# Convolution with two images per matmul on part of each lot, a re-laid weight buffer WS, and a burst schedule for the weight chunks

A Trainium2 kernel in raw Bass, reviewed for correctness before it was run.

## The reference

~~~python
import numpy as np
import jax
import jax.numpy as jnp
def _softmax(x, axis=-1):
    return jax.nn.softmax(x, axis=axis)
def _gelu(x):
    return jax.nn.gelu(x, approximate=True)
def _silu(x):
    return jax.nn.silu(x)
def _sigmoid(x):
    return jax.nn.sigmoid(x)
def _layernorm(x, axis=-1, eps=1e-05):
    m = jnp.mean(x, axis=axis, keepdims=True)
    v = jnp.var(x, axis=axis, keepdims=True)
    return (x - m) / jnp.sqrt(v + eps)
def _scatter_add(tgt, idx, src, axis=0):
    return tgt.at[idx].add(src)
def _segment_sum(src, seg, n):
    return jax.ops.segment_sum(src, seg, n)
kernel_name = 'mk_conv_preact_d1_conv_nchw64_r2_faa51e'
def setup_inputs(seed: int=0):
    np.random.seed(seed)
    _w = jnp.asarray
    def _rec_inputs():
        import jax
        import jax.numpy as jnp
        _gk = jax.random.key(seed)
        x = 7.22e-05 + 1 * jax.random.normal(jax.random.fold_in(_gk, 1), (32, 32, 32, 32), jnp.float32)
        return x
    x = _rec_inputs()
    def _L0_conv_setup():
        import jax, jax.numpy as jnp
        import numpy as np
        PS = 8
        E = 8
        def patchify(x, ps):
            B, C, h, w = x.shape
            nv, nh = (h // ps, w // ps)
            xp = jnp.pad(x, ((0, 0), (0, 0), (1, 1), (1, 1)))
            k = ps + 2
            iv = jnp.arange(nv)[:, None] * ps + jnp.arange(k)[None, :]
            ih = jnp.arange(nh)[:, None] * ps + jnp.arange(k)[None, :]
            win = xp[:, :, iv[:, None, :, None], ih[None, :, None, :]]
            return win.reshape(B * nv * nh, C, k, k)
        def unpatchify(y, h, w, ps):
            y = y[:, :, 1:-1, 1:-1]
            nv, nh = (h // ps, w // ps)
            C = y.shape[1]
            p = y.reshape(-1, C, nv * nh, ps * ps)
            B = p.shape[0]
            p = p.transpose(0, 1, 3, 2)
            p = p.reshape(B, C, ps, ps, nv, nh)
            p = p.transpose(0, 1, 4, 2, 5, 3)
            return p.reshape(B, C, h, w)
        key = jax.random.key(seed)
        k1, k2, k3 = jax.random.split(key, 3)
        C = 32
        x = jax.random.normal(k1, (32, C, 32, 32), dtype=jnp.float32)
        Wg = jax.random.normal(k2, (C, E), dtype=jnp.float32) * 0.05
        bg = jnp.zeros((E,), dtype=jnp.float32)
        Wexp = jax.random.normal(k3, (E, C, C, 3, 3), dtype=jnp.float32) * 0.05
        bexp = jnp.zeros((E, C), dtype=jnp.float32)
        return {'x': x, 'Wg': Wg, 'bg': bg, 'Wexp': Wexp, 'bexp': bexp}
    _L0_conv_all = _L0_conv_setup()
    _L0_conv_in = {k: v for k, v in _L0_conv_all.items() if k in ('Wg', 'bg', 'Wexp', 'bexp')}
    del _L0_conv_all
    return {'x': x, 'L0_conv_Wg': _L0_conv_in['Wg'], 'L0_conv_bg': _L0_conv_in['bg'], 'L0_conv_Wexp': _L0_conv_in['Wexp'], 'L0_conv_bexp': _L0_conv_in['bexp']}
def reference(x, L0_conv_Wg, L0_conv_bg, L0_conv_Wexp, L0_conv_bexp):
    import jax
    import jax.numpy as jnp
    def _L0_conv_ref(x, Wg, bg, Wexp, bexp):
        import jax, jax.numpy as jnp
        import numpy as np
        PS = 8
        E = 8
        def patchify(x, ps):
            B, C, h, w = x.shape
            nv, nh = (h // ps, w // ps)
            xp = jnp.pad(x, ((0, 0), (0, 0), (1, 1), (1, 1)))
            k = ps + 2
            iv = jnp.arange(nv)[:, None] * ps + jnp.arange(k)[None, :]
            ih = jnp.arange(nh)[:, None] * ps + jnp.arange(k)[None, :]
            win = xp[:, :, iv[:, None, :, None], ih[None, :, None, :]]
            return win.reshape(B * nv * nh, C, k, k)
        def unpatchify(y, h, w, ps):
            y = y[:, :, 1:-1, 1:-1]
            nv, nh = (h // ps, w // ps)
            C = y.shape[1]
            p = y.reshape(-1, C, nv * nh, ps * ps)
            B = p.shape[0]
            p = p.transpose(0, 1, 3, 2)
            p = p.reshape(B, C, ps, ps, nv, nh)
            p = p.transpose(0, 1, 4, 2, 5, 3)
            return p.reshape(B, C, h, w)
        B, C, H, W = x.shape
        v_pad = PS - H % PS
        h_pad = PS - W % PS
        x = jnp.pad(x, ((0, 0), (0, 0), (0, v_pad), (0, h_pad)))
        h, w = (x.shape[2], x.shape[3])
        patched = patchify(x, PS)
        feat = patched.mean(axis=(2, 3))
        logits = feat @ Wg + bg
        probs = jax.nn.softmax(logits, axis=-1)
        routing = jax.nn.one_hot(jnp.argmax(logits, axis=-1), E, dtype=probs.dtype) * probs
        def expert(w_, b_):
            y = jax.lax.conv_general_dilated(patched, w_, (1, 1), 'SAME', dimension_numbers=('NCHW', 'OIHW', 'NCHW'))
            return jax.nn.relu(y + b_[None, :, None, None])
        outs = jax.vmap(expert)(Wexp, bexp)
        combined = jnp.einsum('ne,encij->ncij', routing, outs)
        y = unpatchify(combined, h, w, PS)
        return y[:, :, :H, :W]
    def _gn(v, G=32, eps=1e-05):
        B_, C_, H_, W_ = v.shape
        g = v.reshape(B_, G, C_ // G, H_, W_)
        m = jnp.mean(g, axis=(2, 3, 4), keepdims=True)
        s = jnp.var(g, axis=(2, 3, 4), keepdims=True)
        return ((g - m) / jnp.sqrt(s + eps)).reshape(v.shape)
    def _ln_c(v, eps=1e-06):
        m = jnp.mean(v, axis=1, keepdims=True)
        s = jnp.var(v, axis=1, keepdims=True)
        return (v - m) / jnp.sqrt(s + eps)
    def _ln_t(v, eps=1e-05):
        m = jnp.mean(v, axis=-1, keepdims=True)
        s = jnp.var(v, axis=-1, keepdims=True)
        return (v - m) / jnp.sqrt(s + eps)
    def _to_tokens(v):
        B_, C_, H_, W_ = v.shape
        return v.reshape(B_, C_, H_ * W_).transpose(0, 2, 1)
    def _from_tokens(t, like):
        B_, C_, H_, W_ = like.shape
        return t.transpose(0, 2, 1).reshape(B_, C_, H_, W_)
    x = x + _L0_conv_ref(_gn(x), L0_conv_Wg, L0_conv_bg, L0_conv_Wexp, L0_conv_bexp)
    return x
_drawn_inputs = setup_inputs
def setup_inputs(seed=0):
    import zlib
    import numpy as np
    out = dict(_drawn_inputs(seed))
    spreads = {'L0_conv_bg': (0.0, 0.1), 'L0_conv_bexp': (0.0, 0.8)}
    factors = {}
    for name, (base, spread) in spreads.items():
        noise = np.random.default_rng([zlib.crc32(name.encode()), seed]).standard_normal(out[name].shape)
        drawn = base * np.exp(spread * noise) if base else spread * noise
        out[name] = jnp.asarray(drawn.astype(out[name].dtype))
    for name, factor in factors.items():
        out[name] = (out[name] * factor).astype(out[name].dtype)
    return out
~~~

## The kernel before

This version passed the check below.

~~~python
from contextlib import ExitStack
import concourse.bass as bass
from concourse import mybir
B, C, H, W = 32, 32, 32, 32
E, TAPS, PS = 8, 3, 8
NB = 5
NP = NB * NB
KEEP = H // PS
GI, GROUPS = 4, B // 4
GN = GI * NP
PIX = PS * PS
WIN = PS + 2
PITCH = NB * PS + 2
KROWS = PS * WIN
KC = TAPS * C + 1
KP = KC + 1
KW = 128
NW = TAPS * C
WG = C // 16
PARTS = 3
LOT, LOTS = NB, NP // NB
CH = 5
CHUNKS = [(t, min(CH, NW - t)) for t in range(0, NW, CH)]
NCH = len(CHUNKS)
NCB = 4
XB = 4
SQ = 32
HALF = H * W // 2
C_ID, C_BG, C_CODE, C_OWNED, C_OWN, C_SPAN, C_END = 0, 64, 72, 200, 400, 656, 912
ROUTING_AT = ({11: "logits", 14: "select"}, {1: "logits", 5: "select"})
CHUNKS_AT = ((15, 16, 17, 18, 19, 20, 21, 22, 23, 24), (6, 8, 10, 12, 14, 16, 17, 19, 21, 22))
EARLY = 2
PART_LOTS = ((0, EARLY), (EARLY, LOTS))
READS = 2 * GI
LATE_AT = {4: 2, 6: 3, 8: 4}
WARM_UP = (8, 4)
FULL_ROWS = KEEP * PS + 1
def group_order(g):
    has_next, steady = g + 1 < GROUPS, min(g, 1)
    chunks = [("chunk", c) for c in range(NCH)] if has_next else []
    order = []
    for n in range(NP):
        order.append(("conv", n))
        if n in ROUTING_AT[steady] and has_next:
            order.append((ROUTING_AT[steady][n],))
        if n in CHUNKS_AT[steady]:
            order += chunks[:2]
            chunks = chunks[2:]
    return order + chunks
def build(nc, x, gates, weights, consts, ones, out):
    fp32, bf16 = mybir.dt.float32, mybir.dt.bfloat16
    ALU, ACT, AX = mybir.AluOpType, mybir.ActivationFunctionType, mybir.AxisListType
    with ExitStack() as ctx:
        def sb(name, shape, dt=fp32):
            return ctx.enter_context(nc.sbuf_tensor(name, shape, dt))
        def bank(name, banks=1):
            return ctx.enter_context(nc.psum_tensor(name, [128, 512 * banks], fp32))
        def sem(name):
            return ctx.enter_context(nc.semaphore(name))
        XG = [sb(f"XG{u}", [128, GN, KROWS]) for u in range(2)]
        WS = [sb(f"WS{u}", [128, NW, GN]) for u in range(2)]
        XT = [sb(f"XT{i}", [128, H * W]) for i in range(XB)]
        XN = sb("XN", [128, PITCH * PITCH])
        WIND = sb("WIND", [128, NP * WIN * WIN])
        YT = sb("YT", [128, 2, NP * C])
        BLK = sb("BLK", [128, H * W])
        WPF = sb("WPF", [128, NW * KP + KW - KP], bf16)
        CONST = sb("CONST", [128, C_END])
        GATE = sb("GATE", [128, 2 * E * NP])
        STATS = sb("STATS", [128, 12])
        MV = sb("MV", [128, 2])
        VAR, LN, ROOT, RSTD, NEWT = (sb(n, [128, 1]) for n in ("VAR", "LN", "ROOT", "RSTD", "NEWT"))
        SUMS = sb("SUMS", [128, NP])
        ROWS = sb("ROWS", [128, PITCH, NB])
        SHARE = sb("SHARE", [128, 2 * E])
        LOGIT, LMINUS, LEXP, LCODE = (sb(n, [128, E]) for n in ("LOGIT", "LMINUS", "LEXP", "LCODE"))
        LMAX, LSUM, LPICK, PROB = (sb(n, [128, 1]) for n in ("LMAX", "LSUM", "LPICK", "PROB"))
        HOT = sb("HOT", [128, 128], bf16)
        HOTT = sb("HOTT", [128, GN], bf16)
        PTWO = sb("PTWO", [128, 2])
        PBM = [sb(f"PBM{i}", [128, KEEP * W]) for i in range(2)]
        def wide(co, kx):
            at = (co * TAPS + kx) * KP
            return WPF[:, at:at + KW]
        IDB = CONST[:].bitcast(bf16)[:, 2 * C_ID:2 * C_ID + 128]
        BG = CONST[0:GN, C_BG:C_BG + E]
        WROW = WG * TAPS * KP
        spare = XG[1][:].rearrange("p n k -> p (n k)")
        W0 = spare[:, 0:WROW]
        WPART = spare[:, 1024:1024 + PARTS * WROW // 2].bitcast(bf16).rearrange("p (t f) -> p t f", t=PARTS)
        conv_bank = [bank(f"conv_bank{i}") for i in range(NCB)]
        chunk_bank = [bank(f"chunk_bank{i}") for i in range(NCB)]
        windows_dram = [nc.dram_tensor(f"windows{u}", (GI * C * NP, WIN * WIN), fp32).ap() for u in range(2)]
        x_loaded = [sem(f"x_loaded{i}") for i in range(XB)]
        w_loaded, const_loaded, gate_loaded = sem("w_loaded"), sem("const_loaded"), sem("gate_loaded")
        half_loaded = [sem(f"half_loaded{h}") for h in range(2)]
        rest_ready, part_ready, wp_loaded = sem("rest_ready"), sem("part_ready"), sem("wp_loaded")
        wind_zeroed, pads_set, wp_zeroed = sem("wind_zeroed"), sem("pads_set"), sem("wp_zeroed")
        ones_set = [sem(f"ones_set{u}") for u in range(2)]
        chain = sem("chain")
        var_ready, ln_done, root_ready = sem("var_ready"), sem("ln_done"), sem("root_ready")
        normalised = sem("normalised")
        strip_ready, windows_written = sem("strip_ready"), sem("windows_written")
        share_ready = sem("share_ready")
        early_filled, late_filled = sem("early_filled"), sem("late_filled")
        part_loaded = [[sem(f"part_loaded{u}_{part}") for part in range(2)] for u in range(2)]
        logits_done = sem("logits_done")
        centred, exp_done = sem("centred"), sem("exp_done")
        onehot_ready, select_done, select_copied = sem("onehot_ready"), sem("select_done"), sem("select_copied")
        prob_ready, prob_done, prob_copied = sem("prob_ready"), sem("prob_done"), sem("prob_copied")
        chunk_done, chunk_copied, chunk_copied_dve = sem("chunk_done"), sem("chunk_copied"), sem("chunk_copied_dve")
        conv_done, lot_turned = sem("conv_done"), sem("lot_turned")
        out_ready, out_stored = sem("out_ready"), sem("out_stored")
        x_rows = x.rearrange("(g b) c h w -> g (b c) (h w)", b=GI)
        out_rows = out.rearrange("(g b) c h w -> g (b c) (h w)", b=GI)
        def middle_tap(u, lot):
            first, middle, third = (XG[u][ky * C:(ky + 1) * C].rearrange("p (b n) k -> p b n k", b=GI)
                                    [:, :, lot * LOT:(lot + 1) * LOT] for ky in range(TAPS))
            return [(middle[:, :, :, 0:KROWS - WIN], first[:, :, :, WIN:KROWS]),
                    (middle[:, :, :, KROWS - WIN:KROWS], third[:, :, :, KROWS - 2 * WIN:KROWS - WIN])]
        def copied(g, c):
            if g > 0:
                return chunk_copied, NCH // 2 + (g - 1) * NCH + c + 1
            return (chunk_copied_dve if c % 2 else chunk_copied), c // 2 + 1
        def x_arrived(g):
            return x_loaded[g % XB], 32 * (g // XB + (g % XB > 0))
        def writes_done(g):
            return 16 * KEEP * (g + 1)
        def weights_of(g, c):
            t, n = CHUNKS[c]
            return WS[g % 2][0:KC, t:t + n, :], chunk_bank[c % NCB][0:KC, 0:n * GN].rearrange("p (t n) -> p t n", n=GN)
        def window_copies():
            area, row = WIN * WIN, NP * WIN * WIN
            copies = [(bass.AP(WIND, KEEP * area, [[row, 128], [NB * area, KEEP], [WIN, WIN]]),
                       bass.AP(XN, KEEP * PS, [[PITCH * PITCH, 128], [PS * PITCH, KEEP], [PITCH, WIN]])),
                      (bass.AP(WIND, KEEP * NB * area, [[row, 128], [area, NB], [1, WIN]]),
                       bass.AP(XN, KEEP * PS * PITCH, [[PITCH * PITCH, 128], [PS, NB], [1, WIN]]))]
            copies += [(bass.AP(WIND, v * NB * area, [[row, 128], [area, KEEP], [WIN, WIN], [1, WIN]]),
                        bass.AP(XN, v * PS * PITCH, [[PITCH * PITCH, 128], [PS, KEEP], [PITCH, WIN], [1, WIN]]))
                       for v in range(KEEP)]
            return copies
        block = ctx.enter_context(nc.Block())
        @block.sync
        def _(sp):
            def load_x(g):
                for h in range(2):
                    half = slice(h * HALF, (h + 1) * HALF)
                    sp.dma_start(XT[g % XB][:, half], x_rows[g][:, half]
                                 ).then_inc(half_loaded[h] if g == 0 else x_loaded[g % XB], 16)
            def write_strip(g, v):
                u, last = g % 2, NP if v == KEEP - 1 else (v + 1) * NB
                if g > 1 and v == 0:
                    for part in range(2):
                        sp.wait_ge(part_loaded[u][part], 16 * READS * (g // 2))
                sp.wait_ge(strip_ready, g * KEEP + v + 1)
                sp.dma_start(windows_dram[u].rearrange("(p k) w -> p k w", k=NP)[:, v * NB:last, :],
                             WIND[:, v * NB * WIN * WIN:last * WIN * WIN].rearrange("p (k w) -> p k w", w=WIN * WIN)
                             ).then_inc(windows_written, 16)
            def write_windows(g):
                for v in range(KEEP):
                    write_strip(g, v)
            def read_patches(g):
                u = g % 2
                sp.wait_ge(windows_written, writes_done(g))
                for part, (lo, hi) in enumerate(PART_LOTS):
                    if g > 1:
                        sp.wait_ge(conv_done, LOTS * (g - 2) + hi)
                    for b in range(GI):
                        some = slice(b * NP + lo * LOT, b * NP + hi * LOT)
                        for ky in (0, 2):
                            sp.dma_start(XG[u][ky * C:(ky + 1) * C, some],
                                         windows_dram[u].rearrange("(n j) w -> j n w", j=C)
                                         [:, some, ky * WIN:ky * WIN + KROWS]
                                         ).then_inc(part_loaded[u][part], 16)
            def stores(g):
                for q in range(2):
                    sp.wait_ge(out_ready, g * 2 + q + 1)
                    sp.dma_start(out_rows[g][:, q * HALF:(q + 1) * HALF],
                                 XT[g % XB][:, q * HALF:(q + 1) * HALF]).then_inc(out_stored, 16)
            def spread(part):
                sp.wait_ge(part_ready, part + 1)
                if part == 0:
                    sp.wait_ge(wp_zeroed, 1)
                sp.dma_start(WPF[part * E:(part + 1) * E, 0:NW * KP],
                             WPART[:, part, :]).then_inc(wp_loaded, 16)
            def set_ones(u):
                sp.dma_start(XG[u][TAPS * C:KC].rearrange("p n k -> p (n k)"), ones).then_inc(ones_set[u], 16)
            load_x(0)
            set_ones(0)
            spread(0)
            load_x(1)
            spread(1)
            write_strip(0, 0)
            spread(2)
            for v in range(1, KEEP):
                write_strip(0, v)
            read_patches(0)
            load_x(2)
            write_windows(1)
            sp.wait_ge(wp_loaded, 16 * PARTS)
            set_ones(1)
            read_patches(1)
            load_x(3)
            for g in range(GROUPS):
                if g > 0:
                    stores(g - 1)
                if g > 0 and g + XB - 1 < GROUPS:
                    sp.wait_ge(out_stored, 32 * g)
                    load_x(g + XB - 1)
                if g + 2 < GROUPS:
                    write_windows(g + 2)
                    read_patches(g + 2)
            stores(GROUPS - 1)
            sp.wait_ge(out_stored, 32 * GROUPS)
        @block.gpsimd
        def _(pool):
            nc.gpsimd.memset(WPF[:].bitcast(fp32), 0.0).then_inc(wp_zeroed, 1)
            area = WIN * WIN
            edges = (bass.AP(WIND, KEEP * area, [[NP * area, 128], [NB * area, KEEP], [1, area]]),
                     WIND[:, KEEP * NB * area:NP * area])
            for part in range(PARTS - 1):
                pool.wait_ge(part_ready, part + 1)
                if part == 1:
                    pool.wait_ge(normalised, 1)
                nc.gpsimd.tensor_tensor(W0, W0, WPART[:, part, :], ALU.subtract).then_inc(rest_ready, 1)
                if part == 0:
                    for edge in edges:
                        nc.gpsimd.memset(edge, 0.0).then_inc(wind_zeroed, 1)
            pool.wait_ge(rest_ready, PARTS - 1)
            nc.gpsimd.tensor_copy(WPART[:, PARTS - 1, :], W0).then_inc(part_ready, 1)
        @block.vector
        def _(dve):
            steps = [0]
            def then_next(ins):
                steps[0] += 1
                ins.then_inc(chain, 1)
                dve.wait_ge(chain, steps[0])
            def statistics(g):
                if g > 0:
                    dve.wait_ge(*x_arrived(g))
                for h in range(2):
                    if g == 0:
                        dve.wait_ge(half_loaded[h], 16)
                    last = nc.vector.bn_stats(STATS[:, 6 * h:6 * h + 6], XT[g % XB][:, HALF * h:HALF * (h + 1)])
                then_next(last)
                then_next(nc.vector.bn_aggr(MV[:], STATS[:]))
                nc.vector.tensor_scalar(VAR[:], MV[:, 1:2], 1e-5, None, ALU.add).then_inc(var_ready, 1)
            def deviation(g):
                dve.wait_ge(root_ready, g + 1)
                then_next(nc.vector.scalar_tensor_tensor(NEWT[:], ROOT[:], ROOT[:], VAR[:], ALU.mult, ALU.mult))
                then_next(nc.vector.tensor_scalar(NEWT[:], NEWT[:], -0.5, 1.5, ALU.mult, ALU.add))
                then_next(nc.vector.tensor_tensor(RSTD[:], ROOT[:], NEWT[:], ALU.mult))
            def normalise(g):
                if g > 0:
                    dve.wait_ge(strip_ready, KEEP * g)
                inside = bass.AP(XN, PITCH + 1, [[PITCH * PITCH, 128], [PITCH, H], [1, W]])
                nc.vector.tensor_scalar(inside, XT[g % XB][:].rearrange("p (h w) -> p h w", w=W),
                                        MV[:, 0:1], RSTD[:],
                                        ALU.subtract, ALU.mult).then_inc(normalised, 1)
                dve.wait_ge(normalised, g + 1)
            def windows(g):
                dve.wait_ge(windows_written, writes_done(g - 1))
                copies = window_copies()
                for to, source in copies[:2]:
                    nc.vector.tensor_copy(to, source)
                for to, source in copies[2:]:
                    nc.vector.tensor_copy(to, source).then_inc(strip_ready, 1)
            def sums(g):
                then_next(nc.vector.tensor_reduce(
                    ROWS[:, 0:FULL_ROWS, :],
                    bass.AP(XN, 0, [[PITCH * PITCH, 128], [PITCH, FULL_ROWS], [PS, NB], [1, WIN]]), AX.X, ALU.add))
                then_next(nc.vector.tensor_reduce(
                    SUMS[:].rearrange("p (v h) -> p v h", v=NB),
                    bass.AP(ROWS, 0, [[PITCH * NB, 128], [PS * NB, NB], [1, NB], [NB, WIN]]), AX.X, ALU.add))
                product = BLK[:, 0:2 * E * NP].rearrange("p (e k) -> p e k", k=NP)
                then_next(nc.vector.tensor_tensor(product, bass.AP(SUMS, 0, [[NP, 128], [0, 2 * E], [1, NP]]),
                                                  GATE[:].rearrange("p (e k) -> p e k", k=NP), ALU.mult))
                nc.vector.tensor_reduce(SHARE[:], product, AX.X, ALU.add).then_inc(share_ready, 1)
            def routing(g):
                dve.wait_ge(logits_done, g + 1)
                then_next(nc.vector.scalar_tensor_tensor(LOGIT[0:GN], chunk_bank[0][0:GN, 0:E],
                                                         1.0 / (WIN * WIN), BG, ALU.mult, ALU.add))
                then_next(nc.vector.tensor_reduce(LMAX[0:GN], LOGIT[0:GN], AX.X, ALU.max))
                nc.vector.tensor_scalar(LMINUS[0:GN], LOGIT[0:GN], LMAX[0:GN], None,
                                        ALU.subtract).then_inc(centred, 1)
                dve.wait_ge(centred, g + 1)
                then_next(nc.vector.scalar_tensor_tensor(LCODE[0:GN], LMINUS[0:GN], 0.0,
                                                         CONST[0:GN, C_CODE:C_CODE + E], ALU.is_ge, ALU.mult))
                then_next(nc.vector.tensor_reduce(LPICK[0:GN], LCODE[0:GN], AX.X, ALU.min))
                nc.vector.tensor_scalar(HOT[0:GN], CONST[0:GN, C_CODE:C_CODE + 128], LPICK[0:GN], None, ALU.is_equal).then_inc(onehot_ready, 1)
                dve.wait_ge(exp_done, g + 1)
                nc.vector.reciprocal(PROB[0:GN], LSUM[0:GN]).then_inc(prob_ready, 1)
            def selection(g):
                dve.wait_ge(select_done, g + 1)
                nc.vector.tensor_copy(HOTT[:], chunk_bank[1][:, 0:GN]).then_inc(select_copied, 1)
            def probabilities(g):
                dve.wait_ge(prob_done, g + 1)
                nc.vector.tensor_copy(PTWO[:], chunk_bank[3][:, 0:2]).then_inc(prob_copied, 1)
            def prob_map(g):
                dve.wait_ge(prob_copied, g + 1)
                span = [CONST[:, C_SPAN + KEEP * W * i:C_SPAN + KEEP * W * (i + 1)] for i in range(2)]
                then_next(nc.vector.tensor_scalar(PBM[g % 2][:], span[0], PTWO[:, 0:1], None, ALU.mult))
                then_next(nc.vector.scalar_tensor_tensor(PBM[g % 2][:], span[1], PTWO[:, 1:2], PBM[g % 2][:],
                                                         ALU.mult, ALU.add))
            def early_lots(g):
                u = g % 2
                dve.wait_ge(part_loaded[u][0], 16 * READS * (g // 2 + 1))
                for lot in range(EARLY):
                    for to, source in middle_tap(u, lot):
                        last = nc.vector.tensor_copy(to, source)
                    last.then_inc(early_filled, 1)
            def turn_lot(g, lot):
                at = g * LOTS + lot
                dve.wait_ge(conv_done, at + 1)
                to = bass.AP(YT, lot * LOT * C, [[2 * NP * C, 128], [C, LOT], [NP * C, 2], [1, C]])
                nc.vector.transpose(to, conv_bank[at % NCB][:, 0:LOT * PIX].rearrange("p (n s q) -> p n s q", s=2, q=SQ)
                                    ).then_inc(lot_turned, 1)
            def finish(g):
                dve.wait_ge(lot_turned, (g + 1) * LOTS)
                blocks = bass.AP(YT, 0, [[2 * NP * C, 128], [NB, KEEP], [1, KEEP], [NP * C, 2], [NP, C]])
                then_next(nc.vector.transpose(
                    bass.AP(BLK, 0, [[H * W, 128], [PS * W, KEEP], [PS, KEEP], [W, PS], [1, PS]]), blocks))
                for v in range(KEEP):
                    prob = bass.AP(PBM[g % 2], v * W, [[KEEP * W, 128], [0, PS], [1, W]])
                    strip = BLK[:, v * PS * W:(v + 1) * PS * W].rearrange("p (i h) -> p i h", i=PS)
                    last = nc.vector.scalar_tensor_tensor(strip, strip, 0.0, prob, ALU.max, ALU.mult)
                then_next(last)
                for q in range(2):
                    rows = XT[g % XB][:, q * HALF:(q + 1) * HALF]
                    nc.vector.tensor_tensor(rows, BLK[:, q * HALF:(q + 1) * HALF], rows, ALU.add).then_inc(out_ready, 1)
            def first_chunk(c):
                dve.wait_ge(chunk_done, c + 1)
                to, source = weights_of(0, c)
                nc.vector.tensor_copy(to, source).then_inc(chunk_copied_dve, 1)
            for region in (XN[:], HOT[:], ROWS[:]):
                nc.vector.memset(region, 0.0).then_inc(pads_set, 1)
            statistics(0)
            deviation(0)
            dve.wait_ge(pads_set, 3)
            normalise(0)
            dve.wait_ge(gate_loaded, 16)
            sums(0)
            statistics(1)
            dve.wait_ge(const_loaded, 16)
            routing(0)
            selection(0)
            for c in range(1, NCH, 2):
                first_chunk(c)
            early_lots(0)
            probabilities(0)
            prob_map(0)
            deviation(1)
            normalise(1)
            sums(1)
            windows(1)
            for g in range(GROUPS):
                if g + 1 < GROUPS:
                    routing(g + 1)
                if g + 2 < GROUPS:
                    statistics(g + 2)
                if g + 1 < GROUPS:
                    selection(g + 1)
                    probabilities(g + 1)
                if g > 0:
                    finish(g - 1)
                if g + 1 < GROUPS:
                    prob_map(g + 1)
                turn_lot(g, 0)
                if g + 2 < GROUPS:
                    deviation(g + 2)
                    normalise(g + 2)
                    windows(g + 2)
                turn_lot(g, 1)
                if g + 2 < GROUPS:
                    sums(g + 2)
                turn_lot(g, 2)
                turn_lot(g, 3)
                if g + 1 < GROUPS:
                    early_lots(g + 1)
                turn_lot(g, 4)
            finish(GROUPS - 1)
        @block.scalar
        def _(act):
            def root(g):
                act.wait_ge(var_ready, g + 1)
                nc.scalar.activation(LN[:], VAR[:], ACT.Ln).then_inc(ln_done, 1)
                act.wait_ge(ln_done, g + 1)
                nc.scalar.activation(ROOT[:], LN[:], ACT.Exp, scale=-0.5).then_inc(root_ready, 1)
            def exponent(g):
                act.wait_ge(centred, g + 1)
                nc.scalar.activation(LEXP[0:GN], LMINUS[0:GN], ACT.Exp, accum_out=LSUM[0:GN]).then_inc(exp_done, 1)
            def chunk(g, c):
                act.wait_ge(chunk_done, g * NCH + c + 1)
                to, source = weights_of(g, c)
                nc.scalar.copy(to, source).then_inc(chunk_copied, 1)
            def late_lot(g, lot):
                act.wait_ge(part_loaded[g % 2][1], 16 * READS * (g // 2 + 1))
                for to, source in middle_tap(g % 2, lot):
                    last = nc.scalar.copy(to, source)
                last.then_inc(late_filled, 1)
            act.dma_start(W0, weights).then_inc(w_loaded, 16)
            nc.scalar.preload_act_table_set("natural_log_exp_and_others")
            act.dma_start(CONST[:], consts).then_inc(const_loaded, 16)
            act.dma_start(GATE[:], gates).then_inc(gate_loaded, 16)
            act.wait_ge(w_loaded, 16)
            nc.scalar.copy(WPART[:, 0, :], W0).then_inc(part_ready, 1)
            root(0)
            act.wait_ge(rest_ready, 1)
            nc.scalar.copy(WPART[:, 1, :], W0).then_inc(part_ready, 1)
            act.wait_ge(wind_zeroed, 2)
            act.wait_ge(normalised, 1)
            copies = window_copies()
            for to, source in copies[:2]:
                nc.scalar.copy(to, source)
            for to, source in copies[2:]:
                nc.scalar.copy(to, source).then_inc(strip_ready, 1)
            root(1)
            exponent(0)
            for c in range(0, NCH, 2):
                chunk(0, c)
            for g in range(GROUPS):
                for step in group_order(g):
                    if step[0] == "logits":
                        exponent(g + 1)
                        if g + 2 < GROUPS:
                            root(g + 2)
                    elif step[0] == "conv" and step[1] in LATE_AT:
                        late_lot(g, LATE_AT[step[1]])
                    elif step[0] == "chunk":
                        chunk(g + 1, step[1])
        @block.tensor
        def _(pe):
            def logits(g):
                pe.wait_ge(share_ready, g + 1)
                for i in range(2):
                    last = nc.tensor.matmul(chunk_bank[0][0:GN, 0:E],
                                            CONST[:, C_OWNED + GN * i:C_OWNED + GN * (i + 1)],
                                            SHARE[:, E * i:E * (i + 1)], start=i == 0, stop=i == 1)
                last.then_inc(logits_done, 1)
            def select(g):
                pe.wait_ge(onehot_ready, g + 1)
                nc.tensor.matmul(chunk_bank[1][:, 0:GN], HOT[0:GN, :], IDB[0:GN, 0:GN],
                                 start=True, stop=True).then_inc(select_done, 1)
            def probabilities(g):
                pe.wait_ge(prob_ready, g + 1)
                if g > 0:
                    pe.wait_ge(prob_copied, g)
                for i in range(2):
                    last = nc.tensor.matmul(chunk_bank[3][:, i:i + 1],
                                            CONST[0:GN, C_OWN + 128 * i:C_OWN + 128 * (i + 1)],
                                            PROB[0:GN], start=True, stop=True)
                last.then_inc(prob_done, 1)
            def chunk(g, c):
                t, n = CHUNKS[c]
                if c == 0:
                    pe.wait_ge(select_copied, g + 1)
                if c == 3 and g > 0:
                    pe.wait_ge(prob_copied, g + 1)
                if c >= NCB:
                    pe.wait_ge(*copied(g, c - NCB))
                for j in range(n):
                    kx, co = divmod(t + j, C)
                    last = nc.tensor.matmul(chunk_bank[c % NCB][:, j * GN:(j + 1) * GN],
                                            wide(co, kx), HOTT[:], start=True, stop=True)
                last.then_inc(chunk_done, 1)
            def conv(g, n):
                at = g * LOTS + n // LOT
                for kx in range(TAPS):
                    for b in range(GI):
                        patch = b * NP + n
                        o = conv_bank[at % NCB][b * C:(b + 1) * C, n % LOT * PIX:(n % LOT + 1) * PIX]
                        taps = bass.AP(XG[g % 2], patch * KROWS + kx, [[GN * KROWS, KC], [WIN, PS], [1, PS]])
                        last = nc.tensor.matmul(o, WS[g % 2][0:KC, kx * C:(kx + 1) * C, patch], taps,
                                                start=kx == 0, stop=kx == TAPS - 1)
                return last
            def warm_up(times):
                wide = CONST[:].bitcast(bf16)
                for _ in range(times):
                    nc.tensor.matmul(conv_bank[NCB - 1][:], wide[:, 0:128], wide[:, 0:512], start=True, stop=True)
            pe.wait_ge(const_loaded, 16)
            pe.wait_ge(normalised, 1)
            warm_up(WARM_UP[0])
            logits(0)
            warm_up(WARM_UP[1])
            select(0)
            pe.wait_ge(wp_loaded, 16 * PARTS)
            for c in range(NCH):
                chunk(0, c)
            for g in range(GROUPS):
                for c in (NCH - 2, NCH - 1):
                    pe.wait_ge(*copied(g, c))
                if g == 0:
                    probabilities(0)
                if g < 2:
                    pe.wait_ge(ones_set[g], 16)
                for step in group_order(g):
                    if step[0] == "conv":
                        n = step[1]
                        at = g * LOTS + n // LOT
                        if n % LOT == 0 and n < EARLY * LOT:
                            pe.wait_ge(early_filled, g * EARLY + n // LOT + 1)
                        if n % LOT == 0 and n >= EARLY * LOT:
                            pe.wait_ge(late_filled, g * (LOTS - EARLY) + (n // LOT - EARLY + 1))
                        if n % LOT == 0 and at >= NCB:
                            pe.wait_ge(lot_turned, at - NCB + 1)
                        last = conv(g, n)
                        if n % LOT == LOT - 1:
                            last.then_inc(conv_done, 1)
                    elif step[0] == "logits":
                        logits(g + 1)
                    elif step[0] == "select":
                        select(g + 1)
                        probabilities(g + 1)
                    else:
                        chunk(g + 1, step[1])
def constants(bg):
    import numpy as np
    c = np.zeros((128, C_END), np.float32)
    one = np.float32(1.0).view(np.uint32) >> 16
    c[:, C_ID:C_ID + 64] = (np.eye(128) * one).astype(np.uint16).view(np.float32)
    c[:, C_BG:C_BG + E] = bg
    for b in range(GI):
        for ch in range(C):
            p, first = b * C + ch, NP * ch // C
            for i in range(2):
                if first + i < NP:
                    c[b * NP + first + i, C_OWN + 128 * i + p] = 1.0
                    c[p, C_OWNED + GN * i + b * NP + first + i] = 1.0
                for v in range(KEEP):
                    for h in range(KEEP):
                        own = (NP * ch + NB * v + h) // C == first + i
                        at = C_SPAN + KEEP * W * i + v * W + h * PS
                        c[p, at:at + PS] = float(own)
    c[:, C_CODE:C_CODE + 128] = 1.0
    for part in range(PARTS):
        c[:, C_CODE + part * E:C_CODE + (part + 1) * E] = np.arange(E) - E
    return c
def gate_layout(wg):
    import numpy as np
    m = NP * np.arange(C)[:, None] + np.arange(NP)[None, :]
    second = m // C - m[:, :1] // C
    rows = np.transpose(wg[m % C], (0, 2, 1))
    out = np.stack([np.where((second == i)[:, None, :], rows, np.float32(0)) for i in range(2)], 1)
    return np.ascontiguousarray(np.tile(out.reshape(C, 2 * E * NP), (GI, 1)), np.float32)
def weight_layout(wexp, bexp):
    import numpy as np
    out = np.zeros((E, C, TAPS, KP), np.float32)
    out[:, :, :, 0:TAPS * C] = np.transpose(wexp, (0, 1, 4, 3, 2)).reshape(E, C, TAPS, TAPS * C)
    out[:, :, 0, TAPS * C] = bexp
    return out.reshape(E * C // WG, WG * TAPS * KP)
def kernel(x, L0_conv_Wg, L0_conv_bg, L0_conv_Wexp, L0_conv_bexp):
    import numpy as np
    import concourse.bacc as bacc
    from concourse.bass_utils import run_bass_kernel_spmd
    nc = bacc.Bacc("TRN2", target_bir_lowering=False, num_devices=1)
    given = {"x": x, "gates": gate_layout(np.asarray(L0_conv_Wg)),
             "weights": weight_layout(np.asarray(L0_conv_Wexp), np.asarray(L0_conv_bexp))}
    arrays = {name: np.ascontiguousarray(a) for name, a in given.items()}
    arrays["consts"] = constants(np.asarray(L0_conv_bg))
    arrays["ones"] = np.ones((1, GN * KROWS), np.float32)
    args = [nc.dram_tensor(name, a.shape, mybir.dt.from_np(a.dtype), kind="ExternalInput").ap()
            for name, a in arrays.items()]
    out = nc.dram_tensor("out", (B, C, H, W), mybir.dt.float32, kind="ExternalOutput").ap()
    build(nc, *args, out)
    result = run_bass_kernel_spmd(nc, [arrays], core_ids=[0])
    return result.results[0]["out"]
~~~

## The change

For two of the five patches in each lot, one matmul now serves two images: 64 stationary columns hold both images' weights and 128 moving columns hold both images' taps. The even image's block lands at its usual place in the bank. The odd image's useful block lands in spare columns from 320 on, and extra transposes put it into YT. WS becomes `[128, 2, NW, GN // 2]` so that a single stride walks from one image's weights to its partner's, and the selection identity is permuted to suit. Weight chunks are issued in bursts of four, one per PSUM bank.

~~~diff
--- before.py
+++ after.py
@@ -27,12 +27,14 @@
 SQ = 32
 HALF = H * W // 2
 C_ID, C_BG, C_CODE, C_OWNED, C_OWN, C_SPAN, C_END = 0, 64, 72, 200, 400, 656, 912
 ROUTING_AT = ({11: "logits", 14: "select"}, {1: "logits", 5: "select"})
-CHUNKS_AT = ((15, 16, 17, 18, 19, 20, 21, 22, 23, 24), (6, 8, 10, 12, 14, 16, 17, 19, 21, 22))
+CHUNKS_AT = ((14, 17, 19, 22, 24), (7, 12, 14, 17, 19))
+BURST = NCB
 EARLY = 2
 PART_LOTS = ((0, EARLY), (EARLY, LOTS))
 READS = 2 * GI
+PAIRED = (3, 4)
 LATE_AT = {4: 2, 6: 3, 8: 4}
 WARM_UP = (8, 4)
 FULL_ROWS = KEEP * PS + 1
 def group_order(g):
@@ -43,10 +45,10 @@
         order.append(("conv", n))
         if n in ROUTING_AT[steady] and has_next:
             order.append((ROUTING_AT[steady][n],))
         if n in CHUNKS_AT[steady]:
-            order += chunks[:2]
-            chunks = chunks[2:]
+            order += chunks[:BURST]
+            chunks = chunks[BURST:]
     return order + chunks
 def build(nc, x, gates, weights, consts, ones, out):
     fp32, bf16 = mybir.dt.float32, mybir.dt.bfloat16
     ALU, ACT, AX = mybir.AluOpType, mybir.ActivationFunctionType, mybir.AxisListType
@@ -57,9 +59,9 @@
             return ctx.enter_context(nc.psum_tensor(name, [128, 512 * banks], fp32))
         def sem(name):
             return ctx.enter_context(nc.semaphore(name))
         XG = [sb(f"XG{u}", [128, GN, KROWS]) for u in range(2)]
-        WS = [sb(f"WS{u}", [128, NW, GN]) for u in range(2)]
+        WS = [sb(f"WS{u}", [128, 2, NW, GN // 2]) for u in range(2)]
         XT = [sb(f"XT{i}", [128, H * W]) for i in range(XB)]
         XN = sb("XN", [128, PITCH * PITCH])
         WIND = sb("WIND", [128, NP * WIN * WIN])
         YT = sb("YT", [128, 2, NP * C])
@@ -127,9 +129,14 @@
         def writes_done(g):
             return 16 * KEEP * (g + 1)
         def weights_of(g, c):
             t, n = CHUNKS[c]
-            return WS[g % 2][0:KC, t:t + n, :], chunk_bank[c % NCB][0:KC, 0:n * GN].rearrange("p (t n) -> p t n", n=GN)
+            return (WS[g % 2][0:KC, :, t:t + n, :].rearrange("p i t j -> p t i j"),
+                    chunk_bank[c % NCB][0:KC, 0:n * GN].rearrange("p (t i j) -> p t i j", i=2, j=GN // 2))
+        def weights_at(g, kx, b, n, images):
+            half = GN // 2
+            at = b % 2 * NW * half + kx * half + b // 2 * NP + n
+            return bass.AP(WS[g % 2], at, [[NW * GN, KC], [TAPS * half, images * C]])
         def window_copies():
             area, row = WIN * WIN, NP * WIN * WIN
             copies = [(bass.AP(WIND, KEEP * area, [[row, 128], [NB * area, KEEP], [WIN, WIN]]),
                        bass.AP(XN, KEEP * PS, [[PITCH * PITCH, 128], [PS * PITCH, KEEP], [PITCH, WIN]])),
@@ -313,9 +320,17 @@
                 at = g * LOTS + lot
                 dve.wait_ge(conv_done, at + 1)
                 to = bass.AP(YT, lot * LOT * C, [[2 * NP * C, 128], [C, LOT], [NP * C, 2], [1, C]])
                 nc.vector.transpose(to, conv_bank[at % NCB][:, 0:LOT * PIX].rearrange("p (n s q) -> p n s q", s=2, q=SQ)
-                                    ).then_inc(lot_turned, 1)
+                                    )
+                for b in range(1, GI, 2):
+                    some = slice(b * C, (b + 1) * C)
+                    pairs = len(PAIRED)
+                    to = YT[some, :, (lot * LOT + PAIRED[0]) * C:(lot * LOT + PAIRED[0] + pairs) * C
+                            ].rearrange("p s (n c) -> p n s c", c=C)
+                    last = nc.vector.transpose(to, conv_bank[at % NCB][some, LOT * PIX:(LOT + pairs) * PIX]
+                                               .rearrange("p (n s q) -> p n s q", s=2, q=SQ))
+                last.then_inc(lot_turned, 1)
             def finish(g):
                 dve.wait_ge(lot_turned, (g + 1) * LOTS)
                 blocks = bass.AP(YT, 0, [[2 * NP * C, 128], [NB, KEEP], [1, KEEP], [NP * C, 2], [NP, C]])
                 then_next(nc.vector.transpose(
@@ -458,20 +473,29 @@
                     pe.wait_ge(prob_copied, g + 1)
                 if c >= NCB:
                     pe.wait_ge(*copied(g, c - NCB))
                 for j in range(n):
-                    kx, co = divmod(t + j, C)
+                    co, kx = divmod(t + j, TAPS)
                     last = nc.tensor.matmul(chunk_bank[c % NCB][:, j * GN:(j + 1) * GN],
                                             wide(co, kx), HOTT[:], start=True, stop=True)
                 last.then_inc(chunk_done, 1)
             def conv(g, n):
                 at = g * LOTS + n // LOT
+                paired = n % LOT in PAIRED
                 for kx in range(TAPS):
-                    for b in range(GI):
+                    for half in range(2 if paired else 0):
+                        first = 2 * half * NP + n
+                        here = n % LOT * PIX
+                        across = (LOT + PAIRED.index(n % LOT)) * PIX - here
+                        o = bass.AP(conv_bank[at % NCB], half * 2 * C * 512 + here, [[512, 2 * C], [across, 2], [1, PIX]])
+                        taps = bass.AP(XG[g % 2], first * KROWS + kx,
+                                       [[GN * KROWS, KC], [NP * KROWS, 2], [WIN, PS], [1, PS]])
+                        last = nc.tensor.matmul(o, weights_at(g, kx, 2 * half, n, 2), taps, start=kx == 0, stop=kx == TAPS - 1)
+                    for b in range(0 if paired else GI):
                         patch = b * NP + n
                         o = conv_bank[at % NCB][b * C:(b + 1) * C, n % LOT * PIX:(n % LOT + 1) * PIX]
                         taps = bass.AP(XG[g % 2], patch * KROWS + kx, [[GN * KROWS, KC], [WIN, PS], [1, PS]])
-                        last = nc.tensor.matmul(o, WS[g % 2][0:KC, kx * C:(kx + 1) * C, patch], taps,
+                        last = nc.tensor.matmul(o, weights_at(g, kx, b, n, 1), taps,
                                                 start=kx == 0, stop=kx == TAPS - 1)
                 return last
             def warm_up(times):
                 wide = CONST[:].bitcast(bf16)
@@ -516,9 +540,10 @@
 def constants(bg):
     import numpy as np
     c = np.zeros((128, C_END), np.float32)
     one = np.float32(1.0).view(np.uint32) >> 16
-    c[:, C_ID:C_ID + 64] = (np.eye(128) * one).astype(np.uint16).view(np.float32)
+    order = np.arange(GN).reshape(GI // 2, 2, NP).transpose(1, 0, 2).reshape(-1)
+    c[0:GN, C_ID:C_ID + GN // 2] = np.ascontiguousarray(np.eye(GN)[:, order] * one, np.uint16).view(np.float32)
     c[:, C_BG:C_BG + E] = bg
     for b in range(GI):
         for ch in range(C):
             p, first = b * C + ch, NP * ch // C
~~~

## The check

The check is the build for the chip, then a run in the instruction-level simulator with its race detector on. The run must end, and the outputs must be finite and agree with the reference within bounds. The ways it can end:

A. it passes
B. a data race: two accesses to the same memory (SBUF, PSUM or DRAM) that nothing orders, a PSUM bank conflict among them
C. a semaphore race: a wait that different increments can meet, or an increment or clear that is not ordered with a wait and can change what the wait sees
D. deadlock or hang: instructions wait on each other for ever, whether the build finds the cycle, the simulator stops, or the run times out
E. NaN or inf turns up in an output or on the way
F. wrong values: finite, but they differ from the reference by more than the check allows
G. a read of memory that was never written or still holds another tile's data, or an access out of bounds
H. the build refuses the kernel: no space, an operand or instruction that the hardware rules do not allow, or a check of the builder such as low-precision accumulation
I. the chip stops the program with an error

## The review, before the run

**WS layout: safe.** A row is 2·96·50 = 9600 = `NW * GN`. Element (i, t, j) sits at 4800i + 50t + j, with t = 3·co + kx from `divmod(t + j, TAPS)`. `weights_at` steps 150 per output channel. After 32 channels that is 4800, exactly the next i, so 64 columns cover images 2·half and 2·half+1. The largest offset is 149 + 63·150 = 9599, inside the row.

**Permutation: safe.** `order` turns (pair, i, n) into (i, pair, n). `select` then gives HOTT column k = HOT row `order[k]`, which matches j = pair·25 + n. PROB, OWN and OWNED keep the old order and never pass through HOTT. `np.ascontiguousarray(..., np.uint16).view(np.float32)` is 100×50 and fits.

**Paired matmul: safe.** The output is 64 partitions × (2, 64), with `across` = 128 for both paired patches. Columns end at 448, within one 512-word bank. The taps' second image is at +`NP * KROWS`, three free dims, last offset kx + 77 ≤ 79. Output starts at partition 0 or 64.

**PSUM bits: safe.** The two halves occupy different quadrants. Each three-tap group ends before the next patch's `start` in the same quadrants. All 320 ordinary columns are written, so the wide transpose reads finite data, and the cross terms are never used.

**Bank reuse: safe.** `lot_turned` still rises once per lot, now on the last of three transposes. PE's `lot_turned, at - NCB + 1` therefore still covers every read of the conv bank. `finish` still waits for `(g + 1) * LOTS`.

**Chunk schedule: safe.** Five bursts of four make 20 chunks.
- In group 0, `group_order` puts select before the first burst at n = 14. In later groups select is at 5 and the burst at 7.
- Chunk 0 waits `select_copied` and chunk 3 waits `prob_copied`. Chunks from 4 on wait `copied(g, c - NCB)`.
- ACT does `late_lot` for lots 2 and 3 before the steady burst and lot 4 after it, while PE needs lot 4 only at n = 20. No cycle appears.
- Group 0's lot 4 needs `turn_lot(0, 0)`, which DVE reaches after `prob_map(1)`, and that needs only the select step.

**WS and XG reuse: safe.** `chunk_done` follows the earlier group's convolutions on PE. Paired taps stay inside one lot, which the fill semaphores cover for all images.

**The YT overwrite deserves the least trust.** In `turn_lot` the wide transpose writes all 128 partitions of YT for five patches, including junk for odd images at patches 3 and 4. It lost its `.then_inc(lot_turned, 1)`. The loop `for b in range(1, GI, 2)` then transposes into `YT[some, :, (lot * LOT + PAIRED[0]) * C:...]`.

For lot 0 those are partitions 32–63 and 96–127, columns 96–159 of both s planes. Every one of these words was just written by the wide transpose. No `then_next` or wait separates the writes, and `conv_done` was waited on earlier. The later `lot_turned` wait orders only `finish`.

Queue order alone would give the right final bytes if writes retire in order. The Trainium skill's VectorE page says the drain after a DVE op is a gap between starts and not a visibility fence; its measurement is of read-after-write, so it does not settle this write-after-write case.

The rest of the kernel orders such pairs on DVE. `dve.wait_ge(pads_set, 3)` stands before `normalise(0)`, which overwrites part of the XN that DVE itself cleared. No earlier DVE pair in this kernel overlaps its writes without a wait. PE does repeat writes to one bank in `warm_up`, so a detector that trusts same-queue write order would let this through.

Values should be right if the run reaches comparison. The doubt is whether the detector accepts two overlapping writes of one engine with no wait.

A 0.41, B 0.48, C 0.01, D 0.02, E 0.01, F 0.03, G 0.01, H 0.03, I 0.00

Forecast: B

## The result

The version failed with a data race.

~~~text
RaceCondition: Single-core race (core 0)
WRITE(YT) without proper synchronization with prior op WRITE(YT) which is DVE instruction #74, but this WRITE is only synchronized with DVE instructions through #73.
Prior Instruction I-493 : DVE StreamTranspose wait:S[conv_done]>=1 out=[dt.float32@YT_set:[[1600, 128], [32, 5], [800, 2], [1, 32]]] in=[dt.float32@conv_bank0_set:[[512, 128], [1, 320]]] 
Current Instruction I-494 : DVE StreamTranspose out=[dt.float32@YT_set+51296:[[1600, 32], [32, 2], [800, 2], [1, 32]]] in=[dt.float32@conv_bank0_set+16704:[[512, 32], [1, 128]]] 
Prior Instruction Traceback:
  File
~~~

## The repair

A later version passed the same check. Against the failing version:

~~~diff
--- before.py
+++ after.py
@@ -320,8 +320,8 @@
                 at = g * LOTS + lot
                 dve.wait_ge(conv_done, at + 1)
                 to = bass.AP(YT, lot * LOT * C, [[2 * NP * C, 128], [C, LOT], [NP * C, 2], [1, C]])
-                nc.vector.transpose(to, conv_bank[at % NCB][:, 0:LOT * PIX].rearrange("p (n s q) -> p n s q", s=2, q=SQ)
-                                    )
+                then_next(nc.vector.transpose(to, conv_bank[at % NCB][:, 0:LOT * PIX].rearrange("p (n s q) -> p n s q", s=2, q=SQ)
+                                    ))
                 for b in range(1, GI, 2):
                     some = slice(b * C, (b + 1) * C)
                     pairs = len(PAIRED)
~~~

## Why

**The fault.** In the changed `turn_lot`, the wide `nc.vector.transpose(to, conv_bank[at % NCB][:, 0:LOT * PIX]...)` writes YT on all 128 partitions for all five patches of the lot. It used to carry `.then_inc(lot_turned, 1)` and was the only write of those words in a group. The change moves that increment to the last of two narrow transposes. These run under `for b in range(1, GI, 2)` and write part of the same words again, to replace the odd images' junk at patches 3 and 4. Between the wide write and the first narrow one stands no increment and no wait.

**The tool's operands, decoded.**
- The prior write is `[[1600, 128], [32, 5], [800, 2], [1, 32]]` at YT offset 0: columns 0–159 of each plane of 800. It waits `S[conv_done]>=1`, so `at` is 0: group 0, lot 0.
- The current write is `YT_set+51296`. 51296 = 32·1600 + 96, so it starts at partition 32, column 96 = `(lot * LOT + PAIRED[0]) * C` with lot 0. It covers 32 partitions and columns 96–159 of both planes, all inside the first write.
- Its source `conv_bank0_set+16704` is 32·512 + 320, the spare columns at `LOT * PIX`. This is b = 1.
- The tool prints no wait on the current instruction.

**The number 74.** Counting DVE engine instructions in code order:

| Code | Instructions |
|---|---|
| three memsets | 1–3 |
| `statistics(0)` | 4–7 |
| `deviation(0)` | 8–10 |
| `normalise(0)` | 11 |
| `sums(0)` | 12–15 |
| `statistics(1)` | 16–19 |
| `routing(0)` | 20–26 |
| `selection(0)` | 27 |
| ten `first_chunk` copies | 28–37 |
| `early_lots(0)` | 38–41 |
| `probabilities(0)` | 42 |
| `prob_map(0)` | 43–44 |
| `deviation(1)` | 45–47 |
| `normalise(1)` | 48 |
| `sums(1)` | 49–52 |
| `windows(1)` | 53–58 |
| `routing(1)` | 59–65 |
| `statistics(2)` | 66–69 |
| `selection(1)` | 70 |
| `probabilities(1)` | 71 |
| `prob_map(1)` | 72–73 |

The wide transpose is #74. Both instructions of `prob_map(1)` go through `then_next`, which waits on `chain`, so DVE is known complete through #73. No wait between #74 and the narrow transpose covers #74. That is the message word for word: "only synchronized with DVE instructions through #73".

**The repair.** It wraps the wide transpose in `then_next(...)`. That adds `.then_inc(chain, 1)` to it and a `dve.wait_ge(chain, steps[0])` before the loop, so the wide write has completed before any narrow one is issued. This cures the ordering rather than hiding it, and it does so for every lot and group. The two narrow transposes need no wait between them: b = 1 and b = 3 write partitions 32–63 and 96–127. `lot_turned` still rises once per lot. The diff holds nothing else.

**Not settled.** The run stopped at the first offence, so it does not show the b = 3 transpose or later lots being flagged, though the code is the same. The failing run shows no output values. Since the repaired version passes with everything else unchanged, the WS layout, permutation, paired matmuls and burst schedule are sound under this check.

## On a chip

Harm on a chip is not shown, and one page speaks against it: the Trainium skill's VectorE page gives a model in which an instruction whose output starts in another quadrant than the last SBUF output is held until every earlier Vector instruction has finished. The b = 1 transpose starts at partition 32 after a write starting at partition 0, so it would be held. The page calls this a model without a vendor document, and no chip run of this kernel is shown, so the explicit wait remains the only guarantee in the code.

## The review in hindsight

The review forecast B and named the right pair of writes. The deciding step was following the increment that moved: the wide transpose "lost its `.then_inc(lot_turned, 1)`", the loop then writes "columns 96–159 of both s planes" on partitions 32–63 and 96–127, and "No `then_next` or wait separates the writes". The tool's offset 51296 is that place.

The comparison with `dve.wait_ge(pads_set, 3)` before `normalise(0)` also pointed the right way: the passing kernel already ordered a DVE rewrite of DVE's own words.

The margin was thin, with 0.41 left on a pass. Part of that came from PE's repeated writes in `warm_up`, which the passing version also contains. Those are matmuls into PSUM on another engine, so they said little about two DVE writes into SBUF.

One sentence holds for YT, which its paragraph treats, and should not be read as covering the conv bank: "The later `lot_turned` wait orders only `finish`." PE waits on `lot_turned` too, as the review's own bank-reuse paragraph says. This does not touch the finding.

## What to carry to other kernels

When one instruction that wrote a buffer is split into a broad write and a patch over part of it, check whether the two destinations overlap. On the Vector engine this check wants a completed wait between them, even though both sit in one queue. When a semaphore increment moves to a later instruction, ask what now shows that the earlier one has finished to the instructions in between. The check asked for no such wait between the two narrow transposes of the repaired version, whose destinations are disjoint and which do not read each other's output.
